# A change to a kernel

A Trainium2 kernel in Tile for eight cores. Each change is traced through the code before it is run; then its result is given, and at the end why.

## The inputs

From the reference program:

~~~python
kernel_name = 'mk_flamingo_gated_d1_seqx_r4_7771a1'
~~~

The reference program's inputs, by name, type and shape, before any split over the cores:

~~~text
x: bfloat16 [4, 1024, 256]
ctx_1024: bfloat16 [4, 154, 256]
g_xattn: bfloat16 [1]
g_ffn: bfloat16 [1]
L0_xattn_Wq: bfloat16 [256, 256]
L0_xattn_bq: bfloat16 [256]
L0_xattn_Wk: bfloat16 [256, 256]
L0_xattn_bk: bfloat16 [256]
L0_xattn_Wv: bfloat16 [256, 256]
L0_xattn_bv: bfloat16 [256]
L0_xattn_Wo: bfloat16 [256, 256]
L0_xattn_bo: bfloat16 [256]
L0_ffn_w_fc: bfloat16 [1024, 256]
L0_ffn_b_fc: bfloat16 [1024]
L0_ffn_w_proj: bfloat16 [256, 1024]
L0_ffn_b_proj: bfloat16 [256]
~~~

## The kernel

This version passes the check below.

~~~python
import contextlib
import ml_dtypes
import numpy as np
import concourse.bass as bass
import concourse.tile as tile
from concourse import mybir
from concourse.libnrt import PhysicalAddress, get_dma_mask_from_physical, logical_to_physical_core_id
ALL = ("core_a", "core_b", "hbm")
AB = ("core_a", "core_b")
GROUPS = [list(range(8))]
BF = mybir.dt.bfloat16
F32 = mybir.dt.float32
U16 = mybir.dt.uint16
U32 = mybir.dt.uint32
AF = mybir.ActivationFunctionType
OP = mybir.AluOpType
AX = mybir.AxisListType
B, S, D, H = 4, 1024, 256, 16
NK = 154
QR = NK // 2
NM = (S - NK) // 2
M0 = 128 - QR
FF = 1024
NEG = -1e10
TINY = float(2.0 ** -126)
ORDER = """
qb0 qb1 vPe W5 qk0:h x12 qb2 qk1:f x13 zs rd0 x11 qk4:h rd1 ze qk2:h rd4 zb kq0_1:h rd2 kq0_0:h bn1 ex0_1 bn3
qk5:h ag1 qk3:h ex0_0 ag3 vv1 d1:POOL rd5 vv3 bn2 kq12_0:f rd3 rs1 kq12_1:h ex12_0 xr1 kq6_0:h rs3 ex12_1 xm1
xc1 ag2 kq6_1:h d3:DVE d2:POOL ex6_0 xa1 xr3 xt1 ex6_1 xm3 xv1:DVE tgl W4 av0 vv2 xr2 rs2 xc3 xa3 av1 ri0 F1_1
ob0 xm2 ri1 ob1 ot0 F1_0 G1_1 aT0 xc2 xa2 wp0 R1_1 G1_0 ot1 xt3 aT1 e1_1 xv3:ACT R1_0 W2 wp1 xt2 F3_0 x10
xv2:ACT e1_0 c1_1 bn0 F3_1 A1_1:POOL G3_0 c1_0 ag0 vv0 d0:DVE F2_0 R3_0 G3_1 rs0 xr0 T1_1 A1_0:POOL G2_0 F2_1
xm0 e3_0 xc0 V1_1:ACT R3_1 T1_0 xa0 G2_1 c3_0 R2_0 V1_0:ACT W2 xt0 A3_0:POOL xv0:ACT W3 S1_0 e2_0 R2_1 F0_0
c2_0 e3_1 e2_1 A2_0:DVE F0_1 G0_0 c2_1 c3_1 A2_1:DVE A3_1:POOL T3_0 G0_1 R0_0 T2_0 S1_1 V3_0:ACT e0_0 V2_0:ACT
c0_0 R0_1 T3_1 A0_0:POOL S3_0 V3_1:ACT e0_1 O1 T2_1 c0_1 S3_1 A0_1:DVE V2_1:ACT T0_0 O3 T0_1 V0_0:ACT S2_0
V0_1:DVE S2_1 S0_0 O2 S0_1 O0
"""
SENT = (1, 3, 2, 0)
def input_shard_spec():
    return {
        "x": (AB, None, None),
        "ctx_1024": (AB, None, None),
        "L0_ffn_w_fc": (ALL, None),
        "L0_ffn_w_proj": (None, ALL),
    }
def _consts():
    eye = np.eye(128, dtype=np.float32)
    z = np.zeros((128, 120), np.float32)
    z[np.arange(128), 56 + np.arange(128) // 16] = 1.0
    toe = np.zeros((128, NK + QR), np.float32)
    u = np.arange(NK + QR)[None, :]
    q = np.arange(128)[:, None]
    toe[(u - QR) > q] = NEG
    return eye, z, toe
def kernel(tc: tile.TileContext, ins: dict, outs: list) -> None:
    nc = tc.nc
    out = outs[0]
    eye, z, toe = _consts()
    c0 = nc.inline_tensor(np.concatenate([eye, z], 1).astype(ml_dtypes.bfloat16), name="c_eye_z")
    c1 = nc.inline_tensor(toe[:QR].astype(ml_dtypes.bfloat16), name="c_toe")
    es = contextlib.ExitStack()
    with es:
        es.enter_context(tc.manual_schedule(engines={
            mybir.EngineType.PE, mybir.EngineType.DVE, mybir.EngineType.Activation, mybir.EngineType.Pool}))
        sb = es.enter_context(tc.sbuf_pool(name="sb", bufs=1))
        wk = es.enter_context(tc.sbuf_pool(name="wk", bufs=4))
        ph = es.enter_context(tc.psum_pool(name="ph", bufs=3))
        pt = es.enter_context(tc.psum_pool(name="pt", bufs=2))
        px = es.enter_context(tc.psum_pool(name="px", bufs=1))
        pf = es.enter_context(tc.psum_pool(name="pf", bufs=2))
        def hbank():
            return ph.tile([128, 512], F32, name="hbank", tag="hbank")
        def tbank():
            return pt.tile([128, 1024], BF, name="tbank", tag="tbank")
        def fbank():
            return pf.tile([128, 512], F32, name="fbank", tag="fbank")
        ones = sb.tile([128, 128], BF, name="ones")
        nc.vector.memset(ones[:], 1.0)
        mhalf = sb.tile([128, 4], F32, name="mhalf")
        nc.vector.memset(mhalf[:], -0.5)
        fb = px.tile([128, 128], F32, name="fillb", tag="fillb")
        def fill(lhsT, rhs, n):
            for _ in range(n):
                nc.tensor.matmul(fb[0:lhsT.shape[1], 0:rhs.shape[1]], lhsT=lhsT, rhs=rhs, start=True, stop=True)
        pid_sp = nc.sync.partition_id()
        par_sp = pid_sp % 2
        ctx = sb.tile([QR, 2, D], BF, name="ctx")
        nc.scalar.dma_start(out=ctx[:], in_=ins["ctx_1024"][0].rearrange("(t p) d -> p t d", p=QR))
        wsh = sb.tile([128, 512], BF, name="wsh")
        nc.scalar.dma_start(out=wsh[:, 0:256], in_=ins["L0_ffn_w_fc"][:, :])
        nc.scalar.dma_start(out=wsh[:, 256:512].rearrange("p (h k) -> p h k", h=2),
                            in_=ins["L0_ffn_w_proj"][:, :].rearrange("(h p) k -> p h k", p=128))
        def wload(name, eng):
            t = sb.tile([128, 2, D], BF, name="w_" + name)
            eng.dma_start(out=t[:], in_=ins[name][:, :].rearrange("(t p) n -> p t n", p=128))
            return t
        xt = sb.tile([128, 4, D], BF, name="xt")
        xin = ins["x"][0]
        nc.sync.dma_start(out=xt[0:QR, 0, :], in_=xin[bass.ds(par_sp * QR + 2 * NM, QR), :])
        nc.sync.dma_start(out=xt[QR:128, 0, :], in_=xin[bass.ds(par_sp * NM, M0), :])
        cz = sb.tile([128, 248], BF, name="cz")
        nc.scalar.dma_start(out=cz[:], in_=c0[:])
        wkk = wload("L0_xattn_Wk", nc.scalar)
        wo = wload("L0_xattn_Wo", nc.scalar)
        wq = wload("L0_xattn_Wq", nc.sync)
        nc.sync.dma_start(out=xt[:, 1:4, :],
                          in_=xin[bass.ds(par_sp * NM + M0, 384), :].rearrange("(p t) d -> p t d", t=3))
        maskb = sb.tile([QR, NK], BF, name="maskb")
        nc.sync.dma_start(out=maskb[:], in_=c1[:, bass.ds(QR - par_sp * QR, NK)])
        warm = sb.tile([128, 1], F32, name="warm")
        nc.scalar.activation(out=warm[:], in_=mhalf[:, 0:1], func=AF.Tanh)
        g2 = sb.tile([128, 2], BF, name="g2")
        brow = sb.tile([1, 4, D], BF, name="brow")
        auxG = sb.tile([128, 8, 384], BF, name="auxG")
        auxP = sb.tile([128, D], BF, name="auxP")
        nc.vector.memset(auxG[:, :, 0:128], 0.0)
        nc.vector.memset(auxP[:], 0.0)
        nc.gpsimd.dma_start(out=brow[:, 2, :], in_=ins["L0_xattn_bv"][:].unsqueeze(0))
        wv = wload("L0_xattn_Wv", nc.gpsimd)
        for i, n in ((1, "L0_xattn_bk"), (0, "L0_xattn_bq"), (3, "L0_xattn_bo")):
            nc.gpsimd.dma_start(out=brow[:, i, :], in_=ins[n][:].unsqueeze(0))
        nc.gpsimd.dma_start(out=g2[:, 0:1], in_=ins["g_xattn"][:].unsqueeze(0).to_broadcast([128, 1]))
        nc.sync.dma_start(out=g2[:, 1:2], in_=ins["g_ffn"][:].unsqueeze(0).to_broadcast([128, 1]))
        nc.sync.dma_start(out=auxG[16:17, :, 0:128], in_=ins["L0_ffn_b_fc"][:].unsqueeze(0).rearrange("o (r n) -> o r n", r=8))
        nc.sync.dma_start(out=auxP[64:65, :], in_=ins["L0_ffn_b_proj"][:].unsqueeze(0))
        ident = cz[:, 0:128]
        def Z(c, n):
            return cz[:, 128 + 56 - c:128 + 56 - c + n]
        txa = sb.tile([128, 4, 384], BF, name="txa")
        cha = sb.tile([128, 4, 128], BF, name="cha")
        nc.vector.memset(txa[:, :, 256:384], 0.0)
        nc.vector.memset(txa[:, :, 272:273], 1.0)
        nc.vector.memset(cha[:], 0.0)
        nc.vector.memset(cha[:, :, 64:65], 1.0)
        tx = [txa[:, t, :] for t in range(4)]
        ch = [cha[:, t, :] for t in range(4)]
        fill(ones[:], ones[:], 19)
        tg = sb.tile([128, 2], F32, name="tg")
        vP = sb.tile([QR, 2, H, 17], BF, name="vP")
        nc.vector.memset(vP[:, :, :, 16:17], 1.0)
        ds = [sb.tile([128, D], F32, name="d%d" % t) for t in range(4)]
        onek = sb.tile([1, NK], BF, name="onek")
        nc.vector.memset(onek[:], 1.0)
        x1 = sb.tile([128, 4, D], F32, name="x1")
        mv = sb.tile([128, 5, 2], F32, name="mv")
        st = sb.tile([128, 5, 6], F32, name="st")
        ve = sb.tile([128, 5, 2], F32, name="ve")
        rs = sb.tile([128, 5, 2], F32, name="rs")
        sq = sb.tile([128, 2], F32, name="sq")
        nc.vector.memset(sq[:, 0:1], 1.0)
        nc.vector.memset(sq[:, 1:2], 1.0 / 256)
        nmu = sb.tile([128, 1], F32, name="nmu")
        def bn(i):
            nc.vector.bn_stats(out=st[:, i, :], in_=x1[:, i, :])
        def ag(i):
            nc.vector.bn_aggr(out=mv[:, i, :], in_=st[:, i, :])
        def vv(i):
            nc.vector.scalar_tensor_tensor(out=ve[:, i, :], in0=mv[:, i, 1:2].to_broadcast([128, 2]), scalar=1e-5,
                                           in1=sq[:], op0=OP.add, op1=OP.mult)
        def rstd(i):
            nc.gpsimd.tensor_tensor(out=rs[:, i, :], in0=ve[:, i, :], in1=mhalf[:, 0:2], op=OP.pow)
        csp = fbank()
        for kk in range(2):
            for t in range(2):
                nc.tensor.matmul(csp[:, kk:kk + 1], lhsT=ctx[:, t, 128 * kk:128 * kk + 128],
                                 rhs=ones[0:QR, 0:1], start=(t == 0), stop=(t == 1))
        cmT = sb.tile([128, 2], BF, name="cmT")
        nc.vector.tensor_scalar(out=cmT[:], in0=csp[:, 0:2], scalar1=1.0 / NK, scalar2=None, op0=OP.mult)
        fill(ones[:], ones[:], 18)
        ctxTp = tbank()
        for kk in range(2):
            for t in range(2):
                nc.tensor.transpose(ctxTp[:, 256 * kk + 128 * t:256 * kk + 128 * t + QR],
                                    ctx[:, t, 128 * kk:128 * kk + 128], ident[0:QR, 0:QR])
        ctxT = sb.tile([128, 2, NK], BF, name="ctxT")
        nc.scalar.copy(out=ctxT[:].rearrange("p k (t j) -> p k t j", t=2),
                       in_=ctxTp[:, 0:512].rearrange("p (k t j) -> p k t j", k=2, t=2)[:, :, :, 0:QR])
        vmp = fbank()
        for m in range(2):
            nc.tensor.matmul(vmp[:, m:m + 1], lhsT=brow[:, 2, 128 * m:128 * m + 128], rhs=ones[0:1, 0:1],
                             start=True, stop=False)
            for kk in range(2):
                nc.tensor.matmul(vmp[:, m:m + 1], lhsT=wv[:, kk, 128 * m:128 * m + 128], rhs=cmT[:, kk:kk + 1],
                                 start=False, stop=(kk == 1))
        wam = sb.tile([128, 16], BF, name="wam")
        w3 = wsh[:].rearrange("p (b k) -> p b k", k=32)
        wc = sb.tile([128, 16], BF, name="wc")
        we = sb.tile([128, 16], BF, name="we")
        wt = sb.tile([128, 512], BF, name="wt")
        wt3 = wt[:].rearrange("p (b k) -> p b k", k=32)
        wqz = sb.tile([128, 512], BF, name="wqz")
        xn = sb.tile([128, D], BF, name="xn")
        vmB = sb.tile([128, 2, 128], BF, name="vmB")
        nc.vector.tensor_reduce(out=wam[:], in_=w3, axis=AX.X, op=OP.max, apply_absolute_value=True)
        nc.vector.bn_stats(out=st[:, 4, :], in_=xt[:, 0, :])
        nc.vector.tensor_scalar(out=we[:].bitcast(U16), in0=wam[:].bitcast(U16), scalar1=0x7F80,
                                scalar2=None, op0=OP.bitwise_and)
        nc.vector.bn_aggr(out=mv[:, 4, :], in_=st[:, 4, :])
        nc.vector.tensor_scalar(out=wc[:], in0=we[:], scalar1=TINY, scalar2=24.0, op0=OP.max, op1=OP.mult)
        vv(4)
        wcb = wc[:].unsqueeze(2).to_broadcast([128, 16, 32])
        nc.vector.tensor_tensor(out=wt3, in0=w3, in1=wcb, op=OP.add)
        rstd(4)
        nc.vector.scalar_tensor_tensor(out=nmu[:], in0=mv[:, 4, 0:1], scalar=-1.0, in1=rs[:, 4, 0:1],
                                       op0=OP.mult, op1=OP.mult)
        nc.scalar.activation(out=xn[:], in_=xt[:, 0, :], func=AF.Identity, scale=rs[:, 4, 0:1], bias=nmu[:])
        nc.vector.tensor_copy(out=vmB[:], in_=vmp[:, 0:2].unsqueeze(2).to_broadcast([128, 2, 128]))
        nc.vector.tensor_tensor(out=wqz[:].rearrange("p (b k) -> p b k", k=32), in0=wt3, in1=wcb, op=OP.subtract)
        nc.scalar.activation(out=tg[:, 0:1], in_=g2[:, 0:1], func=AF.Tanh)
        vp = hbank()
        for t in range(2):
            nc.tensor.matmul(vp[0:QR, D * t:D * t + D], lhsT=ones[0:1, 0:QR], rhs=brow[:, 2, :],
                             start=(t == 0), stop=False)
        for t in range(2):
            for kk in range(2):
                nc.tensor.matmul(vp[0:QR, D * t:D * t + D], lhsT=ctxT[:, kk, QR * t:QR * t + QR],
                                 rhs=wv[:, kk, :], start=False, stop=(t + kk == 2))
        kp = fbank()
        for m in range(2):
            nc.tensor.matmul(kp[:, m * NK:m * NK + NK], lhsT=brow[:, 1, 128 * m:128 * m + 128],
                             rhs=onek[:], start=(m == 0), stop=False)
        for m in range(2):
            for kk in range(2):
                nc.tensor.matmul(kp[:, m * NK:m * NK + NK], lhsT=wkk[:, kk, 128 * m:128 * m + 128],
                                 rhs=ctxT[:, kk, :], start=False, stop=(m + kk == 2))
        kT = sb.tile([128, 2, NK], BF, name="kT")
        nc.scalar.copy(out=kT[:].rearrange("p m j -> p (m j)"), in_=kp[:, 0:2 * NK])
        cp = fbank()
        nc.tensor.matmul(cp[:, 0:256], lhsT=ones[0:1, 0:128], rhs=brow[:, 3, :], start=True, stop=False)
        qp = hbank()
        for m in range(2):
            nc.tensor.matmul(qp[:, m * QR:m * QR + QR], lhsT=brow[:, 0, 128 * m:128 * m + 128],
                             rhs=ones[0:1, 0:QR], start=(m == 0), stop=False)
        for kk in range(2):
            nc.tensor.matmul(cp[:, 0:256], lhsT=vmB[:, kk, :], rhs=wo[:, kk, :], start=False, stop=(kk == 1))
        xnTp = tbank()
        for kk in range(2):
            nc.tensor.transpose(xnTp[:, 128 * kk:128 * kk + QR], xn[0:QR, 128 * kk:128 * kk + 128],
                                ident[0:QR, 0:QR])
        xnT = sb.tile([128, 2, QR], BF, name="xnT")
        nc.scalar.copy(out=xnT[:], in_=xnTp[:, 0:256].rearrange("p (k j) -> p k j", k=2)[:, :, 0:QR])
        ctg = sb.tile([128, D], F32, name="ctg")
        nc.scalar.activation(out=ctg[:], in_=cp[:, 0:256], func=AF.Copy, scale=tg[:, 0:1])
        fill(ones[:], ones[:], 2)
        wtp = tbank()
        for i in range(4):
            nc.tensor.transpose(wtp[:, 128 * i:128 * i + 128], wqz[:, 128 * i:128 * i + 128], ident)
        wsend = sb.tile([128, 512], BF, name="wsend")
        nc.scalar.copy(out=wsend[:], in_=wtp[:, 0:512])
        wall = sb.tile([128, 8, 512], BF, name="wall")
        rv = [sb.tile([128, 8, D], BF, name="rv%d" % t) for t in range(4)]
        cc = es.enter_context(tc.collective(replica_groups=GROUPS, shared_outs=[wall[:], auxG[:]] + [r[:] for r in rv], sems=6))
        inc = cc.remote_dma_broadcast_einops(wall[:], wsend[:], remote_sem=cc.sems[4], repeat="R p f -> S p R f")
        cc.wait_inc(cc.sems[4], inc, acquire=[wall[:]])
        for m in range(2):
            for kk in range(2):
                nc.tensor.matmul(qp[:, m * QR:m * QR + QR], lhsT=wq[:, kk, 128 * m:128 * m + 128],
                                 rhs=xnT[:, kk, :], start=False, stop=(m + kk == 2))
        qbd = sb.tile([128, 2, 8, QR], BF, name="qbd")
        def qblock(i):
            m, a, b_ = ((0, 0, 3), (0, 3, 8), (1, 0, 8))[i]
            nc.vector.tensor_tensor(
                out=qbd[:, m, a:b_],
                in0=qp[:, m * QR:m * QR + QR].unsqueeze(1).to_broadcast([128, b_ - a, QR]),
                in1=Z(0, 8)[:, a:b_].unsqueeze(2).to_broadcast([128, b_ - a, QR]), op=OP.mult)
        xqs = [sb.tile([128, 3, 128], BF, name="xq%d" % t) for t in range(4)]
        def expo(out_, amax):
            nc.vector.tensor_scalar(out=out_.bitcast(U32), in0=amax.bitcast(U32), scalar1=0x7F800000,
                                    scalar2=None, op0=OP.bitwise_and)
        def shift(out_, e, n):
            nc.vector.tensor_scalar(out=out_, in0=e.unsqueeze(2).to_broadcast([128, n, 2]),
                                    scalar1=TINY, scalar2=24.0, op0=OP.max, op1=OP.mult)
        amx = [sb.tile([128, 8], F32, name="amx%d" % t) for t in range(4)]
        ebx = [sb.tile([128, 8], F32, name="ebx%d" % t) for t in range(4)]
        def center(t, eng):
            eng.tensor_scalar(out=ds[t][:], in0=x1[:, t, :], scalar1=mv[:, t, 0:1], scalar2=None, op0=OP.subtract)
        def xred(t):
            nc.vector.tensor_reduce(out=amx[t][:], in_=ds[t][:].rearrange("p (b k) -> p b k", k=32),
                                    axis=AX.X, op=OP.max, apply_absolute_value=True)
        def xm(t):
            nc.vector.tensor_scalar(out=ebx[t][:], in0=amx[t][:], scalar1=rs[:, t, 1:2], scalar2=16 * TINY,
                                    op0=OP.mult, op1=OP.max)
        def xc(t):
            hi = ebx[t][:].bitcast(U16).rearrange("p (b h) -> p b h", h=2)[:, :, 1:2]
            nc.vector.tensor_scalar(out=tx[t][:, 256:272].bitcast(U16).rearrange("p (b h) -> p b h", h=2),
                                    in0=hi.to_broadcast([128, 8, 2]), scalar1=0x7F80, scalar2=0x0040,
                                    op0=OP.bitwise_and, op1=OP.bitwise_or)
        def xa(t):
            c3 = tx[t][:, 256:272].rearrange("p (b h) -> p b h", h=2)
            nc.vector.scalar_tensor_tensor(out=tx[t][:, 0:256].rearrange("p (b k) -> p b k", k=32),
                                           in0=ds[t][:].rearrange("p (b k) -> p b k", k=32), scalar=rs[:, t, 0:1],
                                           in1=c3[:, :, 0:1].to_broadcast([128, 8, 32]), op0=OP.mult, op1=OP.add)
        xps = {}
        def copy(eng, out_, in_):
            if eng == "ACT":
                nc.scalar.copy(out=out_, in_=in_)
            else:
                nc.vector.tensor_copy(out=out_, in_=in_)
        def xtr(t):
            xp = xps[t] = tbank()
            for kk in range(3):
                nc.tensor.transpose(xp[:, 128 * kk:128 * kk + 128], tx[t][:, 128 * kk:128 * kk + 128], ident)
        def xv(t, eng):
            copy(eng, xqs[t][:].rearrange("p a b -> p (a b)"), xps[t][:, 0:384])
        negm = sb.tile([QR, H], BF, name="negm")
        pT = sb.tile([QR, 2, H, QR], BF, name="pT")
        rds = {}
        def qk(g, bank):
            lp = bank()
            hs = list(range(3 * g, min(3 * g + 3, H)))
            n = len(hs)
            reg = lp[0:QR, 0:n * NK].rearrange("p (h k) -> p h k", k=NK)
            rds[g] = (reg, hs[0], n)
            nc.tensor.matmul(reg, lhsT=ident[0:QR, 0:QR],
                             rhs=maskb[:].unsqueeze(1).to_broadcast([QR, n, NK]), start=True, stop=False)
            for i, h in enumerate(hs):
                nc.tensor.matmul(lp[0:QR, i * NK:(i + 1) * NK], lhsT=qbd[:, h // 8, h % 8, :],
                                 rhs=kT[:, h // 8, :], start=False, stop=(i == n - 1))
        def rd(g):
            reg, h0, n = rds[g]
            nc.vector.tensor_reduce(out=negm[:, h0:h0 + n], in_=reg, axis=AX.X, op=OP.max, negate=True)
        lts = {}
        def kq(h0, n, t, bank):
            lt = lts[h0, t] = bank()
            reg = lt[0:QR, 0:n * QR].rearrange("p (h k) -> p h k", k=QR)
            nc.tensor.matmul(reg, lhsT=maskb[:, QR * t:QR * t + QR],
                             rhs=ident[0:QR, 0:QR].unsqueeze(1).to_broadcast([QR, n, QR]),
                             start=True, stop=False)
            for a, b_ in ((h0, min(8, h0 + n)), (max(8, h0), h0 + n)):
                if a < b_:
                    nc.tensor.matmul(lt[0:QR, (a - h0) * QR:(b_ - h0) * QR],
                                     lhsT=kT[:, a // 8, QR * t:QR * t + QR],
                                     rhs=qbd[:, a // 8, a % 8:a % 8 + b_ - a, :], start=False, stop=False)
            for i in range(n):
                nc.tensor.matmul(lt[0:QR, i * QR:(i + 1) * QR],
                                 lhsT=negm[:, h0 + i:h0 + i + 1].to_broadcast([QR, QR]),
                                 rhs=ident[0:QR, 0:QR], start=False, stop=(i == n - 1))
        def ex(h0, n, t):
            nc.scalar.activation(out=pT[:, t, h0:h0 + n, :].rearrange("p h q -> p (h q)"),
                                 in_=lts[h0, t][0:QR, 0:n * QR], func=AF.Exp, scale=0.25)
        zsend = sb.tile([16, 384], BF, name="zsend")
        zz = {}
        def zsum():
            sp = zz["b"] = fbank()
            for kk in range(2):
                nc.tensor.matmul(sp[0:16, 0:128], lhsT=Z(8 * kk, 16), rhs=wsend[:, 128 * kk:128 * kk + 128],
                                 start=(kk == 0), stop=(kk == 1))
            nc.tensor.matmul(sp[0:16, 128:384], lhsT=Z(0, 16), rhs=wsend[:, 256:512], start=True, stop=True)
        def zev():
            nc.scalar.activation(out=zsend[:], in_=zz["b"][0:16, 0:384], func=AF.Copy, scale=-1.0)
        def zbc():
            inc = cc.remote_dma_broadcast_einops(auxG[0:16, :, :], zsend[:], remote_sem=cc.sems[5],
                                                 repeat="R p f -> S p R f")
            cc.wait_inc(cc.sems[5], inc, acquire=[auxG[0:16, :, :]])
            for r in range(8):
                nc.sync.dma_start(out=auxP[8 * r:8 * r + 8, :], in_=auxG[0:8, r, 128:384])
        aT = sb.tile([128, 2, 128], BF, name="aT")
        nc.gpsimd.tensor_copy(out=aT[:, :, QR:128], in_=vmB[:, :, QR:128])
        att = {}
        rinv = sb.tile([QR, H], F32, name="rinv")
        ob = sb.tile([QR, H, 16], BF, name="ob")
        obf = ob[:].rearrange("p h d -> p (h d)")
        PARTS = ((0, 12), (12, 16))
        def av(i):
            if i == 0:
                att["op"] = fbank()
            op_ = att["op"]
            for h in range(*PARTS[i]):
                for t in range(2):
                    nc.tensor.matmul(op_[0:QR, 17 * h:17 * h + 17], lhsT=pT[:, t, h, :], rhs=vP[:, t, h, :],
                                     start=(t == 0), stop=(t == 1))
        def op3(i):
            a, b_ = PARTS[i]
            return att["op"][0:QR, 17 * a:17 * b_].rearrange("p (h d) -> p h d", d=17)
        def ri(i):
            a, b_ = PARTS[i]
            nc.vector.reciprocal(out=rinv[:, a:b_], in_=op3(i)[:, :, 16])
        def obm(i):
            a, b_ = PARTS[i]
            nc.vector.tensor_tensor(out=ob[:, a:b_], in0=op3(i)[:, :, 0:16],
                                    in1=rinv[:, a:b_].unsqueeze(2).to_broadcast([QR, b_ - a, 16]), op=OP.mult)
        def otr(kk):
            oTp = att["oT", kk] = tbank()
            nc.tensor.transpose(oTp[:, 0:QR], obf[:, 128 * kk:128 * kk + 128], ident[0:QR, 0:QR])
        def aTc(kk):
            nc.vector.tensor_copy(out=aT[:, kk, 0:QR], in_=att["oT", kk][:, 0:QR])
        def wom(kk):
            if kk == 0:
                att["wo"] = fbank()
                nc.tensor.matmul(att["wo"][:, 0:256], lhsT=ones[0:1, 0:128], rhs=brow[:, 3, :], start=True, stop=False)
            nc.tensor.matmul(att["wo"][:, 0:256], lhsT=aT[:, kk, :], rhs=wo[:, kk, :], start=False, stop=(kk == 1))
        def gate(t, src):
            nc.vector.scalar_tensor_tensor(out=x1[:, t, :], in0=src[:, 0:256], scalar=tg[:, 0:1], in1=xt[:, t, :],
                                           op0=OP.mult, op1=OP.add)
        def plus(t):
            nc.gpsimd.tensor_tensor(out=x1[:, t, :], in0=xt[:, t, :], in1=ctg[:], op=OP.add)
        def vPe():
            nc.scalar.copy(out=vP[:, :, :, 0:16], in_=vp[0:QR, :].rearrange("p (t h d) -> p t h d", t=2, d=16))
        def tgl():
            nc.scalar.activation(out=tg[:, 1:2], in_=g2[:, 1:2], func=AF.Tanh)
            nc.scalar.activation(out=warm[:], in_=mhalf[:, 0:1], func=AF.Gelu)
        hfs = [sb.tile([128, 2, 512], F32, name="hf%d" % t) for t in range(4)]
        ths = [sb.tile([128, 2, 512], BF, name="th%d" % t) for t in range(4)]
        hqs = [sb.tile([128, 9, 128], BF, name="hq%d" % t) for t in range(4)]
        hps = {}
        def fc1(t, half):
            xq = xqs[t]
            hp = hps[t, half] = hbank()
            for kk in range(2):
                nc.tensor.matmul(hp[:], lhsT=xq[:, kk, :],
                                 rhs=wall[:, 4 * half:4 * half + 4, 128 * kk:128 * kk + 128],
                                 start=(kk == 0), stop=False)
            nc.tensor.matmul(hp[:], lhsT=xq[:, 2, :], rhs=auxG[:, 4 * half:4 * half + 4, 0:128],
                             start=False, stop=True)
        def gelu(t, half):
            nc.scalar.activation(out=hfs[t][:, half, :], in_=hps[t, half][:], func=AF.Gelu)
        amh = [sb.tile([128, 2, 16], F32, name="amh%d" % t) for t in range(4)]
        def hred(t, half):
            nc.vector.tensor_reduce(out=amh[t][:, half, :], in_=hfs[t][:, half, :].rearrange("p (b k) -> p b k", k=32),
                                    axis=AX.X, op=OP.max, apply_absolute_value=True)
        ebh = [sb.tile([128, 2, 16], F32, name="ebh%d" % t) for t in range(4)]
        def he(t, half):
            expo(ebh[t][:, half, :], amh[t][:, half, :])
        def hc(t, half):
            shift(ch[t][:, 32 * half:32 * half + 32].rearrange("p (b h) -> p b h", h=2), ebh[t][:, half, :], 16)
        def hadd(t, half, eng):
            cb = ch[t][:, 32 * half:32 * half + 32].rearrange("p (b h) -> p b h", h=2)[:, :, 0:1]
            eng.tensor_tensor(out=ths[t][:, half, :].rearrange("p (b k) -> p b k", k=32),
                              in0=hfs[t][:, half, :].rearrange("p (b k) -> p b k", k=32),
                              in1=cb.to_broadcast([128, 16, 32]), op=OP.add)
        tps = {}
        def htr(t, half):
            tp = tps[t, half] = tbank()
            for j in range(4):
                nc.tensor.transpose(tp[:, 128 * j:128 * j + 128], ths[t][:, half, 128 * j:128 * j + 128], ident)
            if half:
                nc.tensor.transpose(tp[:, 512:640], ch[t], ident)
        def hv(t, half, eng):
            n = 640 if half else 512
            copy(eng, hqs[t][:].rearrange("p a b -> p (a b)")[:, 512 * half:512 * half + n],
                 tps[t, half][:, 0:n])
        fps = {}
        def fc2(t, half):
            hq = hqs[t]
            if half == 0:
                fps[t] = fbank()
            fp = fps[t]
            for j in range(4 * half, 4 * half + 4):
                nc.tensor.matmul(fp[:, 0:256], lhsT=hq[:, j, :], rhs=wall[:, j, 256:512],
                                 start=(j == 0), stop=False)
            if half:
                nc.tensor.matmul(fp[:, 0:256], lhsT=hq[:, 8, :], rhs=auxP[:], start=False, stop=True)
        obs = [sb.tile([128, D], BF, name="ob%d" % t) for t in range(4)]
        def final(t):
            nc.vector.scalar_tensor_tensor(out=obs[t][:], in0=fps[t][:, 0:256], scalar=tg[:, 1:2], in1=x1[:, t, :],
                                           op0=OP.mult, op1=OP.add)
        def receivers():
            for arm in tc.SwitchCoreId([mybir.EngineType.Pool], n=512):
                rank = arm.logical % 8
                phys = [logical_to_physical_core_id(arm.logical - rank + r, arm.node_id_4, trn_type="TRN2")
                        for r in range(8)]
                assert phys[rank] == arm.pa.phys, (phys, arm)
                dst = PhysicalAddress.from_phys(phys[0])
                masks = [get_dma_mask_from_physical(p, phys[0]) for p in phys]
                for i, t in enumerate(SENT):
                    cc.remote_dma(rv[t][:, rank, :], obs[t][:], remote_sem=cc.sems[i], pid=dst.pnc,
                                  routing_id=arm.pa.rid, dma_engine_mask=masks[rank])
                if rank == 0:
                    for i, t in enumerate(SENT):
                        cc.wait_inc(cc.sems[i], sum(m.bit_count() for m in masks), acquire=[rv[t][:]])
        def store(t):
            r4 = rv[t][:].rearrange("q (b p) d -> q p b d", p=2)
            om = out[:, 0:2 * NM, :].rearrange("b (p r) d -> r p b d", p=2)
            oa = out[:, 2 * NM:S, :].rearrange("b (p r) d -> r p b d", p=2)
            for p in range(2):
                if t == 0:
                    nc.sync.dma_start(out=oa[:, p], in_=r4[0:QR, p])
                    nc.sync.dma_start(out=om[0:M0, p], in_=r4[QR:128, p])
                else:
                    nc.sync.dma_start(out=om[M0:NM, p].rearrange("(q t) b d -> t q b d", t=3)[t - 1], in_=r4[:, p])
        tasks = {"vPe": vPe, "tgl": tgl, "x10": lambda: gate(0, att["wo"]),
                 "zs": zsum, "ze": zev, "zb": zbc}
        def task(name, eng):
            if name in tasks:
                return tasks[name]()
            veng = nc.gpsimd if eng == "POOL" else nc.vector
            kind, rest = name[:2], name[2:]
            if kind in ("kq", "ex"):
                h0, t = (int(v) for v in rest.split("_"))
                n = min(6, H - h0)
                return kq(h0, n, t, fbank if eng == "f" else hbank) if kind == "kq" else ex(h0, n, t)
            if kind == "qk":
                return qk(int(rest), fbank if eng == "f" else hbank)
            if kind == "xv":
                return xv(int(rest), eng)
            simple = {"qb": qblock, "rd": rd, "bn": bn, "ag": ag, "vv": vv, "rs": rstd, "xr": xred, "xm": xm,
                      "xc": xc, "xa": xa, "xt": xtr, "x1": plus, "av": av, "ri": ri, "ob": obm,
                      "ot": otr, "aT": aTc, "wp": wom}
            if kind in simple:
                return simple[kind](int(rest))
            c, rest = name[0], name[1:]
            if c == "d":
                return center(int(rest), veng)
            if c == "O":
                return final(int(rest))
            if c == "W":
                return fill(ones[:], ones[:], int(rest))
            t, h = (int(v) for v in rest.split("_"))
            if c == "A":
                return hadd(t, h, veng)
            if c == "V":
                return hv(t, h, eng)
            return {"F": fc1, "G": gelu, "R": hred, "e": he, "c": hc, "T": htr, "S": fc2}[c](t, h)
        for item in ORDER.split():
            name, _, eng = item.partition(":")
            task(name, eng)
        receivers()
        with tc.If(pid_sp == 0):
            for t in SENT:
                store(t)
~~~

## The check

Each version is built for the chip and then run in the instruction-level simulator with its race detector on. The run must end, and the outputs must be finite and agree with the reference within bounds. A version can fail by a data race, a semaphore race, a deadlock, NaN or inf, wrong values, a read of memory that it has not written, or a refusal by the build. The simulator fills memory that was never written with NaN and refuses most reads of bytes that still belong to an earlier tile. Tile gives a tile its slot at its first write; tiles of one tag take their slots in the order in which the code first writes them, while other ready work may be reordered; a deadlock over slots is found when the kernel is built. The race detector takes semaphore waits and drains, with what follows from them, as order. Queue order serves between TensorE's matmuls and transposes, except in the row-tile case below; on another engine it does not order a compute instruction's write after an earlier compute instruction's read, whatever the distance. It also counts as data races, when nothing orders them, two engines on one PSUM bank and 32-partition quadrant, reads included; two matmuls from different row tiles of one tiling mode into one bank and quadrant; and two Pool instructions in which different Q7 cores both read or both write the same 16 partitions, the cores being counted from each operand's start partition. A wait on an engine's compute instruction covers its earlier compute instructions. Most reads of SBUF or PSUM bytes last written under another tensor's name are refused, padding included.

## Change 1, to the kernel above

~~~diff
--- before.py
+++ after.py
@@ -188,59 +188,54 @@
         wt = sb.tile([128, 512], BF, name="wt")
         wt3 = wt[:].rearrange("p (b k) -> p b k", k=32)
         wqz = sb.tile([128, 512], BF, name="wqz")
-        xn = sb.tile([128, D], BF, name="xn")
+        xn = sb.tile([QR, D], BF, name="xn")
         vmB = sb.tile([128, 2, 128], BF, name="vmB")
+        xs, xm_, xv_, xr_ = st[0:QR, 4, :], mv[0:QR, 4, :], ve[0:QR, 4, 0:1], rs[0:QR, 4, 0:1]
+        nc.vector.bn_stats(out=xs, in_=xt[0:QR, 0, :])
         nc.vector.tensor_reduce(out=wam[:], in_=w3, axis=AX.X, op=OP.max, apply_absolute_value=True)
-        nc.vector.bn_stats(out=st[:, 4, :], in_=xt[:, 0, :])
+        nc.vector.bn_aggr(out=xm_, in_=xs)
         nc.vector.tensor_scalar(out=we[:].bitcast(U16), in0=wam[:].bitcast(U16), scalar1=0x7F80,
                                 scalar2=None, op0=OP.bitwise_and)
-        nc.vector.bn_aggr(out=mv[:, 4, :], in_=st[:, 4, :])
+        nc.vector.tensor_scalar(out=xv_, in0=xm_[:, 1:2], scalar1=1e-5, scalar2=None, op0=OP.add)
+        nc.gpsimd.tensor_tensor(out=xr_, in0=xv_, in1=mhalf[0:QR, 0:1], op=OP.pow)
         nc.vector.tensor_scalar(out=wc[:], in0=we[:], scalar1=TINY, scalar2=24.0, op0=OP.max, op1=OP.mult)
-        vv(4)
         wcb = wc[:].unsqueeze(2).to_broadcast([128, 16, 32])
         nc.vector.tensor_tensor(out=wt3, in0=w3, in1=wcb, op=OP.add)
-        rstd(4)
-        nc.vector.scalar_tensor_tensor(out=nmu[:], in0=mv[:, 4, 0:1], scalar=-1.0, in1=rs[:, 4, 0:1],
+        nc.vector.scalar_tensor_tensor(out=nmu[0:QR], in0=xm_[:, 0:1], scalar=-1.0, in1=xr_,
                                        op0=OP.mult, op1=OP.mult)
-        nc.scalar.activation(out=xn[:], in_=xt[:, 0, :], func=AF.Identity, scale=rs[:, 4, 0:1], bias=nmu[:])
+        nc.scalar.activation(out=xn[:], in_=xt[0:QR, 0, :], func=AF.Identity, scale=xr_, bias=nmu[0:QR])
+        nc.vector.tensor_tensor(out=wqz[:].rearrange("p (b k) -> p b k", k=32), in0=wt3, in1=wcb, op=OP.subtract)
         nc.vector.tensor_copy(out=vmB[:], in_=vmp[:, 0:2].unsqueeze(2).to_broadcast([128, 2, 128]))
-        nc.vector.tensor_tensor(out=wqz[:].rearrange("p (b k) -> p b k", k=32), in0=wt3, in1=wcb, op=OP.subtract)
-        nc.scalar.activation(out=tg[:, 0:1], in_=g2[:, 0:1], func=AF.Tanh)
+        kp = fbank()
+        for m in range(2):
+            nc.tensor.matmul(kp[:, m * NK:m * NK + NK], lhsT=brow[:, 1, 128 * m:128 * m + 128],
+                             rhs=onek[:], start=(m == 0), stop=False)
+        qp = hbank()
+        for m in range(2):
+            nc.tensor.matmul(qp[:, m * QR:m * QR + QR], lhsT=brow[:, 0, 128 * m:128 * m + 128],
+                             rhs=ones[0:1, 0:QR], start=(m == 0), stop=False)
+        for m in range(2):
+            for kk in range(2):
+                nc.tensor.matmul(kp[:, m * NK:m * NK + NK], lhsT=wkk[:, kk, 128 * m:128 * m + 128],
+                                 rhs=ctxT[:, kk, :], start=False, stop=(m + kk == 2))
+        fill(ones[:], ones[:], 2)
+        xnTp = tbank()
+        for kk in range(2):
+            nc.tensor.transpose(xnTp[:, 128 * kk:128 * kk + QR], xn[:, 128 * kk:128 * kk + 128],
+                                ident[0:QR, 0:QR])
+        xnT = sb.tile([128, 2, QR], BF, name="xnT")
+        nc.scalar.copy(out=xnT[:], in_=xnTp[:, 0:256].rearrange("p (k j) -> p k j", k=2)[:, :, 0:QR])
+        kT = sb.tile([128, 2, NK], BF, name="kT")
+        nc.scalar.copy(out=kT[:].rearrange("p m j -> p (m j)"), in_=kp[:, 0:2 * NK])
+        fill(ones[:], ones[:], 2)
         vp = hbank()
         for t in range(2):
             nc.tensor.matmul(vp[0:QR, D * t:D * t + D], lhsT=ones[0:1, 0:QR], rhs=brow[:, 2, :],
                              start=(t == 0), stop=False)
-        for t in range(2):
-            for kk in range(2):
-                nc.tensor.matmul(vp[0:QR, D * t:D * t + D], lhsT=ctxT[:, kk, QR * t:QR * t + QR],
-                                 rhs=wv[:, kk, :], start=False, stop=(t + kk == 2))
-        kp = fbank()
-        for m in range(2):
-            nc.tensor.matmul(kp[:, m * NK:m * NK + NK], lhsT=brow[:, 1, 128 * m:128 * m + 128],
-                             rhs=onek[:], start=(m == 0), stop=False)
         for m in range(2):
             for kk in range(2):
-                nc.tensor.matmul(kp[:, m * NK:m * NK + NK], lhsT=wkk[:, kk, 128 * m:128 * m + 128],
-                                 rhs=ctxT[:, kk, :], start=False, stop=(m + kk == 2))
-        kT = sb.tile([128, 2, NK], BF, name="kT")
-        nc.scalar.copy(out=kT[:].rearrange("p m j -> p (m j)"), in_=kp[:, 0:2 * NK])
-        cp = fbank()
-        nc.tensor.matmul(cp[:, 0:256], lhsT=ones[0:1, 0:128], rhs=brow[:, 3, :], start=True, stop=False)
-        qp = hbank()
-        for m in range(2):
-            nc.tensor.matmul(qp[:, m * QR:m * QR + QR], lhsT=brow[:, 0, 128 * m:128 * m + 128],
-                             rhs=ones[0:1, 0:QR], start=(m == 0), stop=False)
-        for kk in range(2):
-            nc.tensor.matmul(cp[:, 0:256], lhsT=vmB[:, kk, :], rhs=wo[:, kk, :], start=False, stop=(kk == 1))
-        xnTp = tbank()
-        for kk in range(2):
-            nc.tensor.transpose(xnTp[:, 128 * kk:128 * kk + QR], xn[0:QR, 128 * kk:128 * kk + 128],
-                                ident[0:QR, 0:QR])
-        xnT = sb.tile([128, 2, QR], BF, name="xnT")
-        nc.scalar.copy(out=xnT[:], in_=xnTp[:, 0:256].rearrange("p (k j) -> p k j", k=2)[:, :, 0:QR])
-        ctg = sb.tile([128, D], F32, name="ctg")
-        nc.scalar.activation(out=ctg[:], in_=cp[:, 0:256], func=AF.Copy, scale=tg[:, 0:1])
-        fill(ones[:], ones[:], 2)
+                nc.tensor.matmul(qp[:, m * QR:m * QR + QR], lhsT=wq[:, kk, 128 * m:128 * m + 128],
+                                 rhs=xnT[:, kk, :], start=False, stop=(m + kk == 2))
         wtp = tbank()
         for i in range(4):
             nc.tensor.transpose(wtp[:, 128 * i:128 * i + 128], wqz[:, 128 * i:128 * i + 128], ident)
@@ -248,13 +243,21 @@
         nc.scalar.copy(out=wsend[:], in_=wtp[:, 0:512])
         wall = sb.tile([128, 8, 512], BF, name="wall")
         rv = [sb.tile([128, 8, D], BF, name="rv%d" % t) for t in range(4)]
-        cc = es.enter_context(tc.collective(replica_groups=GROUPS, shared_outs=[wall[:], auxG[:]] + [r[:] for r in rv], sems=6))
+        cc = es.enter_context(tc.collective(replica_groups=GROUPS, shared_outs=[wall[:], auxG[:]] + [r[:] for r in rv],
+                                            sems=6))
         inc = cc.remote_dma_broadcast_einops(wall[:], wsend[:], remote_sem=cc.sems[4], repeat="R p f -> S p R f")
         cc.wait_inc(cc.sems[4], inc, acquire=[wall[:]])
-        for m in range(2):
+        nc.scalar.activation(out=tg[:, 0:1], in_=g2[:, 0:1], func=AF.Tanh)
+        cp = fbank()
+        nc.tensor.matmul(cp[:, 0:256], lhsT=ones[0:1, 0:128], rhs=brow[:, 3, :], start=True, stop=False)
+        for kk in range(2):
+            nc.tensor.matmul(cp[:, 0:256], lhsT=vmB[:, kk, :], rhs=wo[:, kk, :], start=False, stop=(kk == 1))
+        ctg = sb.tile([128, D], F32, name="ctg")
+        nc.scalar.activation(out=ctg[:], in_=cp[:, 0:256], func=AF.Copy, scale=tg[:, 0:1])
+        for t in range(2):
             for kk in range(2):
-                nc.tensor.matmul(qp[:, m * QR:m * QR + QR], lhsT=wq[:, kk, 128 * m:128 * m + 128],
-                                 rhs=xnT[:, kk, :], start=False, stop=(m + kk == 2))
+                nc.tensor.matmul(vp[0:QR, D * t:D * t + D], lhsT=ctxT[:, kk, QR * t:QR * t + QR],
+                                 rhs=wv[:, kk, :], start=False, stop=(t + kk == 2))
         qbd = sb.tile([128, 2, 8, QR], BF, name="qbd")
         def qblock(i):
             m, a, b_ = ((0, 0, 3), (0, 3, 8), (1, 0, 8))[i]
@@ -453,20 +456,18 @@
         def final(t):
             nc.vector.scalar_tensor_tensor(out=obs[t][:], in0=fps[t][:, 0:256], scalar=tg[:, 1:2], in1=x1[:, t, :],
                                            op0=OP.mult, op1=OP.add)
-        def receivers():
+        def send(t):
             for arm in tc.SwitchCoreId([mybir.EngineType.Pool], n=512):
                 rank = arm.logical % 8
                 phys = [logical_to_physical_core_id(arm.logical - rank + r, arm.node_id_4, trn_type="TRN2")
                         for r in range(8)]
                 assert phys[rank] == arm.pa.phys, (phys, arm)
-                dst = PhysicalAddress.from_phys(phys[0])
                 masks = [get_dma_mask_from_physical(p, phys[0]) for p in phys]
-                for i, t in enumerate(SENT):
-                    cc.remote_dma(rv[t][:, rank, :], obs[t][:], remote_sem=cc.sems[i], pid=dst.pnc,
-                                  routing_id=arm.pa.rid, dma_engine_mask=masks[rank])
+                cc.remote_dma(rv[t][:, rank, :], obs[t][:], remote_sem=cc.sems[t],
+                              pid=PhysicalAddress.from_phys(phys[0]).pnc, routing_id=arm.pa.rid,
+                              dma_engine_mask=masks[rank])
                 if rank == 0:
-                    for i, t in enumerate(SENT):
-                        cc.wait_inc(cc.sems[i], sum(m.bit_count() for m in masks), acquire=[rv[t][:]])
+                    cc.wait_inc(cc.sems[t], sum(k.bit_count() for k in masks), acquire=[rv[t][:]])
         def store(t):
             r4 = rv[t][:].rearrange("q (b p) d -> q p b d", p=2)
             om = out[:, 0:2 * NM, :].rearrange("b (p r) d -> r p b d", p=2)
@@ -502,6 +503,8 @@
                 return center(int(rest), veng)
             if c == "O":
                 return final(int(rest))
+            if c == "N":
+                return send(int(rest))
             if c == "W":
                 return fill(ones[:], ones[:], int(rest))
             t, h = (int(v) for v in rest.split("_"))
@@ -513,7 +516,6 @@
         for item in ORDER.split():
             name, _, eng = item.partition(":")
             task(name, eng)
-        receivers()
         with tc.If(pid_sp == 0):
             for t in SENT:
                 store(t)
~~~

### Trace

1. The hunks in order.
- Hunk 1a (LayerNorm): `xn` shrinks to `[QR, D]`, that is 77 partitions. The statistics chain uses `st[0:QR, 4, :]`, `mv[0:QR, 4, :]`, `ve[0:QR, 4, 0:1]` and `rs[0:QR, 4, 0:1]`, and `vv(4)` and `rstd(4)` are replaced by inline instructions.
- Hunk 1b (PSUM): `kp` (tag fbank) and `qp` (tag hbank) move forward, `vp` moves behind `qp`, and `cp` moves behind the broadcast. One more `fill` of 2 appears.
- Hunk 2: the `cc` call is rewrapped. `tg` column 0, `cp` and `ctg` sit after the weight broadcast, and the last `vp` matmuls come there too.
- Hunk 3: `receivers()` becomes `send(t)`, with semaphore index `t` instead of `i`.
- Hunk 4: `task` gains `if c == "N": return send(int(rest))`.
- Hunk 5: the call `receivers()` is removed. The definition of `ORDER` appears in no hunk, and the first hunk has equal start lines, 188 and 188, so nothing above it gained or lost lines.

2. LayerNorm chain. Does every read have a writer on its 77 partitions? `bn_stats` writes `xs` from `xt[0:QR, 0, :]`, which one sync DMA fills. `bn_aggr` writes `xm_`, two columns. `xv_` is `xm_[:, 1:2]` plus 1e-5. The Pool `pow` takes `xv_` and `mhalf[0:QR, 0:1]`, both SBUF, and writes `xr_`. `nmu[0:QR]` reads `xm_[:, 0:1]` and `xr_`, and the activation takes scale and bias `[77, 1]`. Column 1 of `ve` and `rs` for index 4 is no longer written, and no printed line reads it. All SBUF operands start at partition 0, so no quadrant mismatch occurs. The names `xs`, `xm_`, `xv_` and `xr_` do not hide the later functions `xm` and `xv`. Later `vv(0)` to `vv(3)` touch other columns. The transposes read `xn[:, 128*kk:...]`, all 77 rows with `ident[0:QR, 0:QR]`: complete.

3. Fbank slots (2). First writes go `csp`, `vmp`, `kp`, `cp`, then `qk1:f`, `zs`. `kp` needs `csp` free, and its reader `cmT` comes far earlier. `cp` needs `vmp` free; its reader `vmB` stands on VectorE after `wqz`, with no dependence on `cp`. `qk1` needs `kp` free; `kT` reads it on ScalarE before `wsend`. `zs` needs `cp` free; `ctg` reads it before `vPe` on ScalarE. No cycle.

4. Hbank slots (3). The order is now `qp`, `vp`, `qk0`, `qk2`. `qk2` takes the slot of `qp`, whose readers are `qb0`, `qb1`, `qb2`, all placed before `qk2` in `ORDER`. `qk4` takes the slot of `vp`, read by `vPe` near the start. Does anything in `qb2` wait on `qk2`? It reads `qp` and `Z(0, 8)` only, so the chain ends there.

5. Tbank slots (2): `ctxTp`, `xnTp`, `wtp`. `wtp` needs the `ctxT` copy, done before `xn`. ScalarE order is `ctxT`, `xn`, `xnT`, `kT`, `wsend`, `tg`, `ctg`. TensorE finishes `kp` before the `xnTp` transposes, which wait on `xn`; `xnT` waits on the transposes and `kT` follows. Each wait looks backwards.

6. Accumulation groups. `vp` opens with `start=True` for t=0 only, columns 0:256; t=1 writes columns 256:512 with bits cleared. The PSUM page of the Trainium skill says the first clears the bank over the written quadrants and the later write without the flag overwrites. The `vp` group stays open while `qp`, `wtp`, `cp` and the fills write, but each of those is another bank, so no `start` clears its bits. `kp` has the same form with 154-column halves, ending at 308, and `qp` with 77-column halves. The moved `stop` flags fall on the last matmul, t=1, kk=1. Sums come out the same.

7. Move of `tg` and `ctg`. The readers of `ctg` are the `plus` tasks from `x12` on, and of `tg[:, 0:1]` the `gate` task; both follow in code. `vmB` is written before `cp` reads it. The `aT` Pool copy also follows it. These are ordinary tile dependencies.

8. The output transfer. Who calls `send`? The only caller is `task`, under `c == "N"`, with `c` the first character of an item of `ORDER`. First items: `qb0 qb1 vPe W5`. Middle: `T1_1 A1_0:POOL G2_0 F2_1`. Last: `S2_1 S0_0 O2 S0_1 O0`. Going through the nine lines, the capital initials are W, F, G, R, A, T, V, S and O. No item begins with N. So the loop `for item in ORDER.split()` never enters `send`.

9. Consequence. The removed `receivers()` held all four `cc.remote_dma(rv[t][:, rank, :], obs[t][:], ...)` and the four waits with `acquire=[rv[t][:]]`. Nothing else writes `rv`: the list of tiles is only created and named in `shared_outs`, and the broadcasts fill `wall` and `auxG`. `final(t)` still writes `obs`, which now nobody reads.

10. The reader remains. On core 0, `store(1)` is first: `r4 = rv[1][:].rearrange(...)`, then `nc.sync.dma_start(out=om[M0:NM, p]..., in_=r4[:, p])`. It reads 128 partitions by the even ranks of `rv1`, bytes with no writer. The simulator holds NaN there, and a read of unwritten memory is refused by the check. Does a wait hang instead? With the sends, the waits on `cc.sems[0..3]` went too, so nothing waits for a missing increment. Does a semaphore race come first? Unused semaphores have neither side.

11. Had `send` been called, the index change to `cc.sems[t]` would remain one to one over 0 to 3, apart from sems 4 and 5; that closes. Whether naming `rv` in `shared_outs` gives the tiles their slots without a write is not shown by printed lines. If it does not, the build itself would stop on a tile read before any write, which is the same fault met sooner.

12. Weighing. The regrouped front part closes in slots, banks and operands. The certain fault on every schedule is that `store` reads the four `rv` tiles, which no instruction fills. The forecast is a refused read of never-written memory; a NaN in the output, or a build refusal, are the lesser ways the same fault could be reported.

Verdict before the run: it reads memory that it has not written, or goes out of bounds (chance of passing: 3 in 100).

### Result

The version read memory that it had not written, or went out of bounds.

~~~text
concourse.bass_interp.WorkerFailure: Worker process crashed during simulation: 1 (exit code 1)
Worker 1 raised RuntimeError: Attempt to read data for sbuf tensor rv1_296 (id: 52) accessed memory that's uninitialized
~~~

## Trying a fix

Steps 8 to 10 found it: no item of `ORDER` begins with N, so `send` never runs, and `store(1)`, first by `SENT`, reads the `rv1` that the message names uninitialized. A repair has to supply the four N items, each behind its own `final` task, because `send(t)` reads `obs[t]`.

~~~diff
--- before.py
+++ after.py
@@ -32,6 +32,6 @@
 xm0 e3_0 xc0 V1_1:ACT R3_1 T1_0 xa0 G2_1 c3_0 R2_0 V1_0:ACT W2 xt0 A3_0:POOL xv0:ACT W3 S1_0 e2_0 R2_1 F0_0
 c2_0 e3_1 e2_1 A2_0:DVE F0_1 G0_0 c2_1 c3_1 A2_1:DVE A3_1:POOL T3_0 G0_1 R0_0 T2_0 S1_1 V3_0:ACT e0_0 V2_0:ACT
-c0_0 R0_1 T3_1 A0_0:POOL S3_0 V3_1:ACT e0_1 O1 T2_1 c0_1 S3_1 A0_1:DVE V2_1:ACT T0_0 O3 T0_1 V0_0:ACT S2_0
-V0_1:DVE S2_1 S0_0 O2 S0_1 O0
+c0_0 R0_1 T3_1 A0_0:POOL S3_0 V3_1:ACT e0_1 O1 N1 T2_1 c0_1 S3_1 A0_1:DVE V2_1:ACT T0_0 O3 N3 T0_1 V0_0:ACT S2_0
+V0_1:DVE S2_1 S0_0 O2 N2 S0_1 O0 N0
 """
 SENT = (1, 3, 2, 0)
~~~

Each `send(t)` now follows the write of `obs[t]`, and all eight ranks fill `rv[t]` on rank 0, whose stores wait through `acquire`. The last Pool task, `A0_0:POOL`, precedes N1, so no Pool compute sits behind a send. Semaphores 0 to 3 stay one per tile. The new risk is four separate Pool switches, three of them amid work of other engines; a fault in the regrouped front part could also surface. Both look small. Chance of passing: 90 in 100.

The patched version passed the check.

The pass confirms that the four N items close the fault, and that four separate switches build and run; the patched version was not run on a chip. The patch cures the fault and keeps the change's send per tile. The N items are not the only possible repair, as the sentence before the patch has it: a loop calling `send(t)` over `SENT` on the line where `receivers()` stood would also fill `rv`, with every send behind the last task in the code (not run).

## Why change 1 failed

The deciding rule, no read of unwritten memory, comes from the check; that the receive tiles have no writer comes from the code. Before the change, the direct call `receivers()` protected these lines: it issued the sends and declared the counts that hold the stores through `acquire=[rv[t][:]]`. By the code, a chip would store whatever bytes SBUF held as the output, so it would be harmed too (not run).

The trace in hindsight. The forecast of the trace was right. Step 8 decided it, by searching `ORDER` for an item beginning with N; steps 9 and 10 followed the missing writes to the first store.

Step 4 is false in its order: it lists `qp`, `vp`, `qk0`, `qk2`, but `ORDER` has `qk4:h` before `qk2:h`. So "`qk2` takes the slot of `qp`" is false: `qk4` takes it, and `qk2` takes that of `vp`. Both readers still come earlier. Step 6 is false where it lets the fills write while the `vp` group is open: both `fill` calls of that part stand before `vp = hbank()`, and the next fill, W5, comes after the last `vp` matmul; its conclusion about banks is untouched. Step 7 leaves out one reader of `tg[:, 0:1]`, the `ctg` activation, which also follows the write.

The first result settles step 11's doubt: the build accepted `rv` unwritten. The pass of the patched version bears out two of its conclusions: the regrouped front part closes, and the index change to `cc.sems[t]` is harmless.

To carry over. When a change moves sends and their acquires from a direct call into tasks dispatched by name, look for those names in the schedule string; if none is there, and nothing else calls the function or fills the receive buffers, those buffers have no writer.
